# A change to a kernel

A Trainium2 kernel in raw Bass. Each change is traced through the code before it is run; then its result is given, and at the end why.

## The inputs

The reference program's inputs, by name, type and shape:

~~~text
x: float32 [32, 128, 128]
ctx_1024: float32 [32, 77, 128]
mask_BxSxS2_ik0: int32 [32, 128, 77]
mask_1x1xSxS2_ik0: int32 [1, 1, 128, 77]
L0_xattn_Wq: float32 [128, 1024]
L0_xattn_Wk: float32 [128, 1024]
L0_xattn_Wv: float32 [128, 1024]
L0_xattn_Wo: float32 [1024, 128]
L0_ffn_kernel: float32 [128, 128]
L0_ffn_bias: float32 [128]
L0_ffn_a: float32 [128, 16]
L0_ffn_b: float32 [16, 128]
L1_xattn_Wq_w: float32 [128, 128]
L1_xattn_Wq_b: float32 [128]
L1_xattn_Wk_w: float32 [128, 128]
L1_xattn_Wk_b: float32 [128]
L1_xattn_Wv_w: float32 [128, 128]
L1_xattn_Wv_b: float32 [128]
L1_xattn_Wo_w: float32 [128, 128]
L1_xattn_Wo_b: float32 [128]
L1_ffn_w_gate: float32 [512, 128]
L1_ffn_w_up: float32 [512, 128]
L1_ffn_w_down: float32 [128, 512]
~~~

## The kernel

This version passes the check below. Parts that the changes do not touch are left out, as marked.

~~~python
from contextlib import ExitStack
import numpy as np
import concourse.bass as bass
from concourse import mybir
ALU = mybir.AluOpType
ACT = mybir.ActivationFunctionType
F32 = mybir.dt.float32
BF16 = mybir.dt.bfloat16
F32R = mybir.dt.float32r
I32 = mybir.dt.int32
AX = mybir.AxisListType.X
R_ADD = bass.bass_isa.ReduceOp.add
R_MAX = bass.bass_isa.ReduceOp.max
B, S, D, KL = 32, 128, 128, 77
PAIRS = B // 2
H0, DK0 = 16, 64
H1, DK1 = 16, 8
TILES = H0 * DK0 // 128
# ... lines 19 to 22 left out
CROW = 96
FOLD = CROW + H0
# ... lines 25 to 27 left out
def constants():
    def bits(a):
        return (np.asarray(a, np.float32).view(np.uint32) >> 16).astype(np.uint16)
    inv = (1.0 / 10000.0 ** (np.arange(0, DK0, 2, dtype=np.float32) / DK0)).astype(np.float32)
    ang = np.arange(S, dtype=np.float32)[None, :] * inv[(np.arange(128) % DK0) // 2][:, None]
    cos, sin = np.cos(ang).astype(np.float32), np.sin(ang).astype(np.float32)
    sin[0::2] *= -1
    rope = np.stack([cos / 8, sin / 8, cos, sin], 1).astype(np.float32)
    fold0 = np.zeros((FOLD, H0, KL), np.float32)
# ... lines 37 to 47 stand in the diff
        fold1[np.arange(KM), t, o + np.arange(KM)] = 1
        fold1[CROW + h, t, o:o + KM] = -1
        t, o = 8 + h // 8, RPAD * (h % 8)
        fold1[KM + np.arange(KR), t, o + np.arange(KR)] = 1
        fold1[CROW + h, t, o:o + KR] = -1
    rows = np.arange(128)
    blk = (rows[:, None] // DK1 == np.arange(H1)[None, :]).astype(np.float32)
    half = (rows[:, None] // 64 == np.arange(2)[None, :]).astype(np.float32)
# ... lines 56 to 62 stand in the diff
    def __init__(self, engine, sem):
        self.engine, self.sem, self.n, self.base = engine, sem, 0, 0
    def did(self, instruction):
        self.n += 1
        return instruction.then_inc(self.sem, 1)
    def wait(self):
        self.engine.wait_ge(self.sem, self.base + self.n)
    def link(self, instruction):
        self.did(instruction)
        self.wait()
    def enter(self, i, first, per):
        self.before, self.per = self.n, per
# ... lines 75 to 78 left out
def later_weights(nc, ctx, t):
    sb = lambda name, shape, dt: ctx.enter_context(nc.sbuf_tensor(name, shape, dt))
    row = lambda name: t[name].rearrange("(a d) -> a d", a=1).broadcast_to([S, D])
    t["f0"] = dict(w=sb("f0_w", [D, D], F32), lora_a=sb("f0_lora_a", [D, 16], F32),
                   lora_b=sb("f0_lora_b", [16, D], F32), bias=sb("f0_bias", [S, 1, D], F32))
    t["a1"] = dict({n: sb("a1_" + n, [D, D], F32) for n in ("wq", "wk", "wv", "wo")},
                   bq=sb("a1_bq", [D, 1], F32), bk=sb("a1_bk", [D, 1], F32),
                   bv=sb("a1_bv", [S, 1, D], F32), bo=sb("a1_bo", [S, 1, D], F32),
                   fold_w=sb("a1_fold_w", [FOLD, 10, 128], BF16), blocks=sb("a1_blocks", [128, 26], F32),
# ... lines 88 to 100 left out
class FfnWeights:
    def __init__(self, nc, ctx, t):
        sb = lambda name, shape, dt: ctx.enter_context(nc.sbuf_tensor("f0_" + name, shape, dt))
# ... lines 104 to 106 left out
        self.row_max, self.step_max, self.lora_turned, self.lora_sbuf, self.lora_done, self.ready = (
            ctx.enter_context(nc.semaphore("f0_" + n))
# ... lines 109 to 134 left out
        sb = lambda name, shape, dt: ctx.enter_context(nc.sbuf_tensor("s1_" + name, shape, dt))
        sem = lambda name: ctx.enter_context(nc.semaphore("s1_" + name))
        self.nc, self.t = nc, t
        self.am = sb("am", [S, FOLD], BF16)
# ... lines 139 to 146 left out
        vector, am, kept = self.nc.vector, self.am, self.kept
# ... lines 148 to 155 left out
        vector.tensor_scalar(self.kept_row[:], self.t["ident"][:], 0.0, kept[:, 0:1], ALU.mult, ALU.add).then_inc(
            self.masks_ready, 1)
# ... lines 158 to 183 left out
        rows = self.t["x"][:, bass.ds(2 * p, 2), :]
        self.nc.gpsimd.tensor_tensor(rows, rows, bias[:].broadcast_to([S, 2, D]), ALU.add).then_inc(self.bias_added, 1)
class LastFfnFront:
    G = 4
    def __init__(self, nc, ctx, t):
        sb = lambda name, shape, dt: ctx.enter_context(nc.sbuf_tensor("f1_" + name, shape, dt))
        sem = lambda name: ctx.enter_context(nc.semaphore("f1_" + name))
# ... lines 191 to 276 left out
    def round_rows(self, pool, steps, g):
# ... lines 278 to 281 left out
        self.nc.gpsimd.tensor_tensor(self.xt[:], self.xt[:], self.plus_magic[:].broadcast_to([S, self.G, D]),
                                     ALU.add).then_inc(self.xt_ready, 1)
def layer0_attention(nc, ctx, t):
    sb = lambda name, shape, dt: ctx.enter_context(nc.sbuf_tensor("a0_" + name, shape, dt))
    sem = lambda name: ctx.enter_context(nc.semaphore("a0_" + name))
    x = t["x"]
    wq, wk, wv = (sb(n, [128, 1024], F32) for n in ("wq", "wk", "wv"))
# ... lines 289 to 295 stand in the diff
    xhat = sb("xhat", [S, 2, D], F32)
# ... lines 297 to 303 stand in the diff
    kr = [sb(f"kr{i}", [128, TILES, 2, KL], F32) for i in range(2)]
    qb = [sb(f"qb{i}", [128, TILES, 2, S], BF16) for i in range(2)]
    kb = [sb(f"kb{i}", [128, TILES, 2, KL], BF16) for i in range(2)]
# ... lines 307 to 320 stand in the diff
    var = sb("var", [S, 2], F32)
# ... lines 322 to 356 stand in the diff
            slot(2 * p + 1, p, p % 2, 1, True)
        with engine.Fori(1, PAIRS // 2 - 1) as i:
            if steps:
                steps.enter(i, 1, per)
# ... lines 361 to 369 left out
    def more_pre(p):
        return not isinstance(p, int) or p + 2 < PAIRS
    def x_chunk(i):
        rows = slice(B // X_CHUNKS * i, B // X_CHUNKS * (i + 1))
# ... lines 374 to 376 left out
    def _(sp):
        def load(p, P):
            sp.dma_start(ctx_in[P][:], t["ctx"][bass.ds(2 * p, 2)].rearrange("b k d -> k b d")).then_inc(inputs_in[P], 16)
            sp.dma_start(mask_in[P][:], t["mask0"][bass.ds(2 * p, 2)].rearrange("b s k -> s b k")).then_inc(inputs_in[P], 16)
# ... lines 381 to 401 stand in the diff
            sp.wait_ge(a_free[0], a_count(p, 0) + 1)
            load(p + 2, P)
        pairs_loop(sp, slot)
    @block.gpsimd
    def _(pool):
        steps = Steps(pool, pool_step)
# ... lines 408 to 416 stand in the diff
        def rope_turn(p, P, k):
            pool.wait_ge(a_free[Q_TASK[k] % 2], a_count(p, Q_TASK[k]) + 1)
            tv = turned[k % 3][:].rearrange("p (n s) -> p n s", s=S)
            sv = straight[k % 3][:].rearrange("p (n s) -> p n s", s=S)
# ... lines 421 to 440 stand in the diff
    @block.vector
    def _(dve):
        steps = Steps(dve, dve_step)
        def masks(p, P):
            dve.wait_ge(inputs_in[P], 32 * (p // 2) + 32 if isinstance(p, int) else (p - P) * 16 + 32)
# ... lines 446 to 471 left out
        def rope_queries(p, P, k):
            T = Q_TASK[k]
            dve.wait_ge(a_full[T % 2], a_count(p, T) + 1)
            dve.wait_ge(roped, Q_GROUPS * p + max(k - 2, 0))
            pv = pa[T % 2][:]
            steps.did(nc.vector.tensor_tensor(
                straight[k % 3][:].rearrange("p (n s) -> p n s", s=S), pv.rearrange("p (n s) -> p n s", s=S),
                rope[:, 0:1, :].broadcast_to([128, 4, S]), ALU.mult))
            nc.vector.stream_shuffle(turned[k % 3][:], pv,
                                     mask=[lane ^ 1 for lane in range(32)]).then_inc(a_free[T % 2], 1)
        def rope_keys(p, P, k):
# ... lines 483 to 528 stand in the diff
        dve.wait_ge(weights_split, 1)
        nc.vector.tensor_tensor(wq_lo[:], wq[:], wq_hi[:].bitcast(F32), ALU.subtract).then_inc(weights_split, 1)
        split_turned(0)
# ... lines 532 to 535 left out
        nc.vector.tensor_tensor(wv_lo[:], wv[:], wv_hi[:].bitcast(F32), ALU.subtract).then_inc(values_split, 1)
        statistics(1)
        for k in range(2, Q_GROUPS):
            rope_queries(0, 0, k)
# ... lines 540 to 550 stand in the diff
            if j == 0:
# ... lines 552 to 602 stand in the diff
        def transposed(p, P):
            act.wait_ge(a_full[0], a_count(p, 0) + 1)
            nc.scalar.copy(ctxT[:], pa[0][:, 2 * S:2 * S + 2 * KL])
            nc.scalar.copy(ctxT_hi[:], pa[0][:, 2 * S:2 * S + 2 * KL])
            nc.scalar.copy(xT_hi[:], pa[0][:, 0:2 * S]).then_inc(hi_ready, 1)
        def values_in(p, P, v):
            bk = V_TASK[v] % 2
            act.wait_ge(a_full[bk], a_count(p, V_TASK[v]) + 1)
            nc.scalar.copy(vs[P][:, v // 2, 8 * (v % 2):8 * (v % 2) + 8, 0:DK0],
                           pa[bk][0:KL, :].rearrange("p (h d) -> p h d", d=DK0)).then_inc(a_free[bk], 1)
        def cast_queries(p, P, k):
            act.wait_ge(roped, Q_GROUPS * p + k + 1)
            nc.scalar.copy(qb[P][:, 2 * k:2 * k + 2], qr[P][:, 2 * k:2 * k + 2])
        def cast_keys(p, P, k):
            act.wait_ge(k_roped, 3 * p + k + 1)
# ... lines 618 to 643 stand in the diff
        act.wait_ge(weights_in, WEIGHTS)
        nc.scalar.copy(wv_hi[:], wv[:]).then_inc(values_split, 1)
# ... lines 646 to 689 stand in the diff
            pe.wait_ge(xhat_ready, p + 1)
            pe.wait_ge(a_free[0], a_count(p, 0))
            for j in range(2):
                nc.tensor.transpose(pa[0][:, j * S:(j + 1) * S], xhat[:, j, :], t["ident"][:])
# ... lines 694 to 701 left out
        def project_queries(p, ks):
            for k in ks:
                if k == 0:
                    pe.wait_ge(a_free[0], a_count(p, 0) + 1)
                bk = Q_TASK[k] % 2
# ... lines 707 to 711 left out
        def project_keys(p, k):
            T, (lo, hi) = K_TASK[k], K_GROUPS[k]
            pe.wait_ge(a_free[T % 2], a_count(p, T))
            for i in range(hi - lo):
                last = nc.tensor.matmul(pa[T % 2][:, 2 * KL * i:2 * KL * i + 2 * KL],
                                        wk[:, 128 * (lo + i):128 * (lo + i) + 128], ctxT[:], start=True, stop=True)
            last.then_inc(a_full[T % 2], 1)
        def project_values(p, v):
            bk = V_TASK[v] % 2
            pe.wait_ge(ctx_ready, p + 1)
            pe.wait_ge(a_free[bk], a_count(p, V_TASK[v]))
# ... lines 723 to 751 stand in the diff
                pe.wait_ge(s_free[ST_BANK[g]], ST_COUNT[g](b))
            for i in range(4):
                for g in pair:
                    h = ST_HEADS[g][i]
# ... lines 756 to 790 stand in the diff
        pe.wait_ge(weights_split, 2)
        project_queries(0, (0, 1, 2))
        pe.wait_ge(weights_in, WEIGHTS)
# ... lines 794 to 853 stand in the diff
                if more_pre(p):
                    transposes(p + 2, P)
# ... lines 856 to 862 stand in the diff
    sem = lambda name: ctx.enter_context(nc.semaphore("a1_" + name))
    x, bank = t["x"], t["bank"]
    wq, wk, wv, wo, bq, bk, bv, bo, fold_w, blocks = (
        t["a1"][n] for n in ("wq", "wk", "wv", "wo", "bq", "bk", "bv", "bo", "fold_w", "blocks"))
    start = t["start"]
    am, ampad, kept_row, masks_ready = start.am, start.ampad, start.kept_row, start.masks_ready
# ... lines 869 to 887 left out
    fold = sb("fold", [FOLD, S], BF16)
    probs = sb("probs", [128, 10, S], F32)
    rec = sb("rec", [S, H1, 1], F32)
    out_n = sb("out_n", [S, H1, DK1], F32)
    outT = sb("outT", [D, S], F32)
    inputs_in = [sem(f"inputs_in{i}") for i in range(2)]
    setup, mask_turned, kept_turned, fold_set = (sem(n) for n in ("setup", "mask_turned", "kept_turned", "fold_set"))
    stats_ready, rstd_ready, xhat_ready, bias_added = (sem(n) for n in ("stats_ready", "rstd_ready", "xhat_ready", "bias_added"))
    a_full, a_free = [sem(f"a_full{i}") for i in range(2)], [sem(f"a_free{i}") for i in range(2)]
    s_full, s_free = [sem(f"s_full{i}") for i in range(3)], [sem(f"s_free{i}") for i in range(3)]
    m_full, fold_ready, maxima_ready = sem("m_full"), sem("fold_ready"), sem("maxima_ready")
    qk_ready, vals_in, vals_ready = sem("qk_ready"), sem("vals_in"), sem("vals_ready")
    keys_ready, cast_done = [sem(f"keys_ready{j}") for j in range(2)], [sem(f"cast_done{j}") for j in range(2)]
    o_full, o_free = [sem(f"o_full{i}") for i in range(2)], [sem(f"o_free{i}") for i in range(2)]
    dve_step, pool_step = sem("dve_step"), sem("pool_step")
    f_xT_ready, f_product, f_done = (sem(n) for n in ("f_xT_ready", "f_product", "f_done"))
    pa, ps, po, pm = bank[0:2], bank[2:5], bank[5:7], bank[7]
    BLK, HALF, EIGHTH = (blocks[:, 0:16], blocks[:, 16:18], blocks[:, 18:26])
    def pairs_loop(engine, slot, steps=None, per=0):
# ... lines 907 to 920 left out
    def more_pre(p):
        return not (isinstance(p, int) and p + 2 >= PAIRS)
# ... lines 923 to 948 left out
        steps = Steps(pool, pool_step)
# ... lines 950 to 959 left out
        def pre(p):
            pool.wait_ge(stats_ready, p + 1)
            nc.gpsimd.tensor_tensor(rstd[:], var[:], t["minus_half"][:, 0:2], ALU.pow).then_inc(rstd_ready, 1)
            pool.wait_ge(setup, 3)
            pool.wait_ge(xhat_ready, p + 1)
            rows = x[:, bass.ds(2 * p, 2), :]
            nc.gpsimd.tensor_tensor(rows, rows, bo[:].broadcast_to([S, 2, D]), ALU.add).then_inc(bias_added, 1)
# ... lines 967 to 1007 left out
        steps = Steps(dve, dve_step)
# ... lines 1009 to 1043 left out
        def values_in(p):
            dve.wait_ge(a_full[0], 2 * p + 2)
            dve.wait_ge(vals_ready, 2 * p)
            steps.did(nc.vector.tensor_tensor(vtmp[:].rearrange("p j m d -> p (j m) d"),
                                              pa[0][:].rearrange("p (n d) -> p n d", d=D),
                                              bv[:].broadcast_to([128, 4, D]), ALU.add))
            steps.wait()
            nc.vector.nop().then_inc(vals_in, 1)
            nc.vector.nop().then_inc(a_free[0], 1)
        def maxima(b):
            for i in range(2):
                dve.wait_ge(s_full[i], 2 * b + 1)
                steps.did(nc.vector.tensor_reduce(max_m[:, 8 * i:8 * i + 8],
                                                  ps[i][:].rearrange("p (h k) -> p h k", k=KM), AX, ALU.max))
            dve.wait_ge(s_full[2], 2 * b + 1)
            steps.link(nc.vector.tensor_reduce(max_r[:], ps[2][:, 0:256].rearrange("p (h k) -> p h k", k=RPAD), AX, ALU.max))
            nc.vector.tensor_tensor(row_max[:], max_m[:], max_r[:], ALU.max).then_inc(maxima_ready, 1)
        def normalise(b):
            dve.wait_ge(o_full[0], b + 1)
            pv = po[0][:, 0:H1 * (DK1 + 1)].rearrange("p (h d) -> p h d", d=DK1 + 1)
            steps.link(nc.vector.reciprocal(rec[:], pv[:, :, DK1:]))
            nc.vector.tensor_tensor(out_n[:], pv[:, :, 0:DK1], rec[:].broadcast_to([S, H1, DK1]),
                                    ALU.mult).then_inc(o_free[0], 1)
# ... lines 1067 to 1142 left out
        def cast_queries(p, P):
            act.wait_ge(a_free[1], p + 1)
            nc.scalar.copy(q1b[P][:], q1[P][:])
        def cast_keys(p, P, j):
            act.wait_ge(keys_ready[j], p + 1)
            nc.scalar.copy(keysb[P][:, j], keys[P][:, j]).then_inc(cast_done[j], 1)
        def fold_in(b):
            act.wait_ge(m_full, b + 1)
            nc.scalar.copy(fold[CROW:FOLD, :], pm[:].bitcast(BF16)[0:H1, 0:S]).then_inc(fold_ready, 1)
        def exps(b):
            for g in range(3):
                act.wait_ge(s_full[g], 2 * b + 2)
                n = 4 if g < 2 else 2
                nc.scalar.activation(probs[:, 4 * g:4 * g + n, :], ps[g][:, 0:n * S].rearrange("p (t s) -> p t s", s=S),
                                     ACT.Exp).then_inc(s_free[g], 1)
        def turned_out(b):
            act.wait_ge(o_full[1], 2 * b + 1)
            nc.scalar.copy(outT[:], po[1][:, 0:S]).then_inc(o_free[1], 1)
# ... lines 1161 to 1199 left out
        nc.tensor.transpose(pm[:].bitcast(BF16)[0:FOLD, 0:S], am[:], t["identb"][:]).then_inc(mask_turned, 1)
        for j in range(2):
            last = nc.tensor.transpose(pa[0][:, j * S:(j + 1) * S], kept_row[:], t["ident"][:])
# ... lines 1203 to 1209 left out
                nc.tensor.transpose(pa[0][:, j * S:(j + 1) * S], xhat[:, j, :], t["ident"][:])
# ... lines 1211 to 1237 left out
                nc.tensor.matmul(out, t["identb"][:], mask_cols, start=True, stop=False)
# ... lines 1239 to 1243 left out
            nc.tensor.transpose(pm[:].bitcast(BF16)[0:H1, 0:S], row_max[:], t["identb"][:]).then_inc(m_full, 1)
# ... lines 1245 to 1279 left out
        def turn_out(b):
            pe.wait_ge(o_free[0], b + 1)
            pe.wait_ge(o_free[1], 2 * b)
            nc.tensor.transpose(po[1][:, 0:S], out_n[:].rearrange("p h d -> p (h d)"), t["ident"][:]).then_inc(o_full[1], 1)
# ... lines 1284 to 1289 left out
                last = nc.tensor.transpose(pm[:, j * S:(j + 1) * S], start.xhat[:, j, :], t["ident"][:])
# ... lines 1291 to 1339 left out
def layer1_ffn(nc, ctx, t):
    sb = lambda name, shape, dt: ctx.enter_context(nc.sbuf_tensor("f1_" + name, shape, dt))
    sem = lambda name: ctx.enter_context(nc.semaphore("f1_" + name))
    x, bank = t["x"], t["bank"]
# ... lines 1344 to 1360 left out
        sem(n) for n in ("gate_full", "up_full", "silu_ready", "h_free", "hid_scaled", "ht_ready", "h_turned",
                         "hqT_ready", "y_full", "y_free"))
    pX, pH, pG, pU, pY = bank[0], bank[1:3], bank[3:5], bank[5:7], bank[7]
    def units_loop(engine, slot, steps=None, per=0):
# ... lines 1365 to 1394 left out
        steps = Steps(pool, pool_step)
# ... lines 1396 to 1408 left out
        steps = Steps(dve, dve_step)
# ... lines 1410 to 1495 left out
    def _(pe):
# ... lines 1497 to 1501 left out
                last = nc.tensor.transpose(pX[:, S * j:S * j + S], xt[:, j, :], t["ident"][:])
# ... lines 1503 to 1517 left out
                    last = nc.tensor.transpose(pH[e][:, S * c:S * c + S], ht[:, e, S * c:S * c + S], t["ident"][:])
# ... lines 1519 to 1531 left out
        def slot(g, u, h, half):
# ... lines 1533 to 1543 left out
def build(nc, t):
    with ExitStack() as top:
        sb = lambda name, shape, dt: top.enter_context(nc.sbuf_tensor(name, shape, dt))
        t["x"] = sb("x_all", [S, B, D], F32)
# ... lines 1548 to 1554 stand in the diff
        t["ffn_weights"] = FfnWeights(nc, top, t)
        t["start"] = Layer1Start(nc, top, t)
        t["front"] = LastFfnFront(nc, top, t)
# ... lines 1558 to 1568 left out
def kernel(**inputs):
    import concourse.bacc as bacc
    from concourse.bass_utils import run_bass_kernel_spmd
    nc = bacc.Bacc("TRN2", target_bir_lowering=False, num_devices=1)
    arrays, t = {}, {}
    named = {INPUTS[n]: np.ascontiguousarray(a) for n, a in inputs.items()}
# ... lines 1575 to 1581 stand in the diff
    return run_bass_kernel_spmd(nc, [arrays], core_ids=[0]).results[0]["out"]
~~~

## The check

Each version is built for the chip and then run in the instruction-level simulator with its race detector on. The run must end, and the outputs must be finite and agree with the reference within bounds. A version can fail by a data race, a semaphore race, a deadlock, NaN or inf, wrong values, a read of memory that it has not written, or a refusal by the build. The simulator fills memory that was never written with NaN and refuses most reads of bytes that still belong to an earlier tile.

## Change 1, to the kernel above

~~~diff
--- before.py
+++ after.py
@@ -37,11 +37,6 @@
     for h in range(H0):
         fold0[np.arange(KL), h, np.arange(KL)] = 1
         fold0[CROW + h, h, :] = -1
-    sel = np.zeros((80, TILES, 128), np.float32)
-    for t in range(TILES):
-        for part in range(3):
-            for e in range(2):
-                sel[32 * part + 8 * (t // 4) + 4 * e + t % 4, t, 64 * e:64 * e + 64] = 1
     fold1 = np.zeros((FOLD, 10, 128), np.float32)
     for h in range(H1):
         t, o = h // 2, 64 * (h % 2)
@@ -56,7 +51,7 @@
     eighth = ((rows[:, None] // RPAD == np.arange(8)[None, :]) & (rows[:, None] % RPAD < KR)).astype(np.float32)
     return {
         "c_rope": rope, "c_id": np.eye(128, dtype=np.float32), "c_idb": bits(np.eye(128)),
-        "c_fold0": bits(fold0), "c_sel": bits(sel), "c_fold1": bits(fold1),
+        "c_fold0": bits(fold0), "c_fold1": bits(fold1),
         "c_blocks": np.concatenate([blk, half, eighth], 1),
     }
 class Steps:
@@ -289,7 +284,6 @@
     wo = sb("wo", [128, TILES, D], F32)
     rope = sb("rope", [128, 4, S], F32)
     fold_w = sb("fold_w", [FOLD, H0, KL], BF16)
-    sel = sb("sel", [80, TILES, 128], BF16)
     ctx_in = [sb(f"ctx_in{i}", [KL, 2, D], F32) for i in range(2)]
     mask_in = [sb(f"mask_in{i}", [S, 2, KL], I32) for i in range(2)]
     am = [sb(f"am{i}", [S, 2, FOLD], BF16) for i in range(2)]
@@ -297,7 +291,8 @@
     wq_hi, wq_lo, wv_hi, wv_lo = (sb(n, [128, 1024], F32R) for n in ("wq_hi", "wq_lo", "wv_hi", "wv_lo"))
     xT_hi, xT_lo = sb("xT_hi", [D, 2 * S], F32R), sb("xT_lo", [D, 2 * S], F32R)
     ctxT, ctxT_hi, ctxT_lo = sb("ctxT", [D, 2 * KL], F32), sb("ctxT_hi", [D, 2 * KL], F32R), sb("ctxT_lo", [D, 2 * KL], F32R)
-    k_turned, k_straight = sb("k_turned", [128, 462], F32), sb("k_straight", [128, 462], F32)
+    k_turned = [sb(f"k_turned{i}", [128, 462], F32) for i in range(2)]
+    k_straight = [sb(f"k_straight{i}", [128, 462], F32) for i in range(2)]
     turned = [sb(f"turned{i}", [128, 512], F32) for i in range(3)]
     straight = [sb(f"straight{i}", [128, 512], F32) for i in range(3)]
     qr = [sb(f"qr{i}", [128, TILES, 2, S], F32) for i in range(2)]
@@ -307,14 +302,9 @@
     vs = [sb(f"vs{i}", [KL, 2, H0, DK0 + 1], F32) for i in range(2)]
     fold = sb("fold", [FOLD, S], BF16)
     probs = sb("probs", [KL, H0, S], F32)
-    oT = sb("oT", [128, TILES, S], F32)
+    rec = sb("rec", [S, H0, 1], F32)
+    out_n = sb("out_n", [S, H0, DK0], F32)
     oTn = sb("oTn", [128, TILES, S], F32)
-    sum_row = sb("sum_row", [DK0 + 1, H0, S], F32)
-    sums = sb("sums", [H0, S], F32)
-    rec = sb("rec", [H0, S], F32)
-    rest = sb("rest", [H0, S], F32)
-    rec2 = sb("rec2", [H0, S], BF16)
-    rec_parts = sb("rec_parts", [80, S], BF16)
     st6 = sb("st6", [S, 2, 6], F32)
     mv = sb("mv", [S, 2, 2], F32)
     kept = sb("kept", [S, 2], F32)
@@ -322,35 +312,37 @@
     rstd = sb("rstd", [S, 2], F32)
     scale = sb("scale", [S, 2], F32)
     bank = t["bank"]
-    pa, ps, po, pm = bank[0:2], bank[2:5], bank[5:7], bank[7]
+    pa, ps, po = bank[0:2], bank[2:5], bank[5:8]
     first_weights_in, weights_in, inputs_in = sem("first_weights_in"), sem("weights_in"), [sem(f"inputs_in{i}") for i in range(2)]
-    WEIGHTS = 16 * 5
+    WEIGHTS = 16 * 4
     x_first_in, x_in = sem("x_first_in"), sem("x_in")
-    sums_in = sem("sums_in")
     setup = sem("setup")
     stats_ready, rstd_ready, xhat_ready = sem("stats_ready"), sem("rstd_ready"), sem("xhat_ready")
     a_full, a_free = [sem(f"a_full{i}") for i in range(2)], [sem(f"a_free{i}") for i in range(2)]
     s_full, s_free = [sem(f"s_full{i}") for i in range(3)], [sem(f"s_free{i}") for i in range(3)]
-    o_full, o_free = [sem(f"o_full{i}") for i in range(2)], [sem(f"o_free{i}") for i in range(2)]
-    m_full, fold_ready, last_maxima = sem("m_full"), sem("fold_ready"), sem("last_maxima")
-    roped, k_roped, cast_done, rec_ready = sem("roped"), sem("k_roped"), sem("cast_done"), sem("rec_ready")
+    values_full, normalised, turned_full, turned_in, out_full, out_added = (
+        sem(n) for n in ("values_full", "normalised", "turned_full", "turned_in", "out_full", "out_added"))
+    roped, k_roped, cast_done = sem("roped"), sem("k_roped"), sem("cast_done")
     weights_split, values_split, hi_ready, ctx_ready = (sem(n) for n in ("weights_split", "values_split", "hi_ready", "ctx_ready"))
     dve_step, pool_step = sem("dve_step"), sem("pool_step")
     a_count = lambda p, k: 6 * p + k // 2
     X_CHUNKS = 8
-    Q_TASK, K_TASK, V_TASK = (1, 2, 3, 5), (6, 7, 9), (4, 8, 10, 11)
+    Q_TASK, K_TASK, V_TASK = (1, 2, 3, 5), (6, 7, 8), (4, 9, 10, 11)
     Q_GROUPS = len(Q_TASK)
     K_GROUPS = ((0, 3), (3, 6), (6, 8))
-    SM_BANK = (ps[1], ps[2], ps[0], pm)
-    SM_FULL, SM_FREE = (s_full[1], s_full[2], s_full[0], m_full), (s_free[1], s_free[2], s_free[0], last_maxima)
-    SM_COUNT = (lambda b: 2 * b, lambda b: 2 * b, lambda b: 3 * b, lambda b: 2 * b)
+    SM_BANK = (1, 2, 0)
+    SM_COUNT = (lambda b: 2 * b, lambda b: 2 * b, lambda b: 4 * b)
+    SM_HEADS = ((0, 2, 4, 6, 8, 10), (1, 3, 5, 7, 9, 11), (12, 14, 13, 15))
+    SM_ORDER = ((2, 0), (1, 0), (2, 1), (1, 1), (0, 0), (1, 2), (0, 1), (1, 3), (0, 2), (1, 4), (0, 3), (1, 5),
+                (0, 4), (2, 2), (0, 5), (2, 3))
+    FOLD_COUNT = lambda b: 4 * b + 1
     ST_BANK = (0, 1, 2, 0)
-    ST_COUNT = (lambda b: 3 * b + 1, lambda b: 2 * b + 1, lambda b: 2 * b + 1, lambda b: 3 * b + 2)
-    SM_HEADS = ((0, 2, 4, 6, 8, 10), (1, 3, 5, 7, 9, 11), (12, 14), (13, 15))
+    ST_COUNT = (lambda b: 4 * b + 2, lambda b: 2 * b + 1, lambda b: 2 * b + 1, lambda b: 4 * b + 3)
     ST_HEADS = ((0, 2, 4, 6), (1, 3, 5, 7), (8, 10, 12, 14), (9, 11, 13, 15))
-    PV_COUNT = (lambda b: 3 * b, lambda b: 4 * b, lambda b: 3 * b + 1, lambda b: 4 * b + 1)
-    R_COUNT = (lambda b: 3 * b + 2, lambda b: 4 * b + 2)
-    OUT_COUNT = lambda b: 4 * b + 3
+    PROBS_SLOT = {h: 4 * g + i for g in range(4) for i, h in enumerate(ST_HEADS[g])}
+    PV_HEADS = (range(0, 6), range(6, 12), range(12, 16))
+    PV_GROUPS = ((0, 1), (2, 3), ())
+    VW = DK0 + 1
     def pairs_loop(engine, slot, steps=None, per=0):
         for p in (0, 1):
             slot(2 * p, p, p % 2, 0, True)
@@ -381,21 +373,16 @@
         load(0, 0)
         for dst, src in ((wq[:], t["Wq0"]), (rope[:], t["c_rope"])):
             sp.dma_start(dst, src).then_inc(first_weights_in, 16)
-        for dst, src in ((wk[:], t["Wk0"]), (wv[:], t["Wv0"]), (wo[:], t["Wo0"].rearrange("(t p) n -> p t n", p=128)), (fold_w[:], t["c_fold0"]),
-                         (sel[:], t["c_sel"])):
+        for dst, src in ((wk[:], t["Wk0"]), (wv[:], t["Wv0"]), (wo[:], t["Wo0"].rearrange("(t p) n -> p t n", p=128)), (fold_w[:], t["c_fold0"])):
             sp.dma_start(dst, src).then_inc(weights_in, 16)
         load(1, 1)
         for i in range(1, X_CHUNKS):
             sp.dma_start(*x_chunk(i)).then_inc(x_in, 16)
         for dst, src in t["later_loads"]:
             sp.dma_start(dst, src).then_inc(t["later_in"], 16)
-        def sums_turn(b):
-            sp.wait_ge(o_free[1], PV_COUNT[3](b) + 1)
-            sp.dma_start(sums[:], sum_row[DK0:DK0 + 1, :, :]).then_inc(sums_in, 16)
         def slot(b, p, P, j, more):
             if j == 0 and more:
                 load_next(p, P)
-            sums_turn(b)
         def load_next(p, P):
             if isinstance(p, int) and p + 2 >= PAIRS:
                 return
@@ -408,9 +395,8 @@
         for i in range(2):
             nc.gpsimd.memset(am[i][:, :, KL:CROW], 0.0).then_inc(setup, 1)
             nc.gpsimd.memset(vs[i][:, :, :, DK0:DK0 + 1], 1.0).then_inc(setup, 1)
-        nc.gpsimd.memset(rec_parts[:], 0.0).then_inc(setup, 1)
         nc.gpsimd.memset(t["minus_half"][:], -0.5).then_inc(setup, 1)
-        pool.wait_ge(setup, 6)
+        pool.wait_ge(setup, 5)
         def pre(p):
             pool.wait_ge(stats_ready, p + 1)
             nc.gpsimd.tensor_tensor(rstd[:], var[:], t["minus_half"][:, 0:2], ALU.pow).then_inc(rstd_ready, 1)
@@ -421,20 +407,35 @@
             steps.link(nc.gpsimd.tensor_tensor(tv, tv, rope[:, 1:2, :].broadcast_to([128, 4, S]), ALU.mult))
             nc.gpsimd.tensor_tensor(qr[P][:, 2 * k:2 * k + 2, :, :].rearrange("p t j s -> p (t j) s"), sv, tv,
                                     ALU.add).then_inc(roped, 1)
+        def rope_keys(p, P, k):
+            lo, hi = K_GROUPS[k]
+            n = 2 * (hi - lo)
+            pool.wait_ge(a_free[K_TASK[k] % 2], a_count(p, K_TASK[k]) + 1)
+            tv = k_turned[k % 2][:, 0:n * KL].rearrange("p (n s) -> p n s", s=KL)
+            steps.link(nc.gpsimd.tensor_tensor(tv, tv, rope[:, 3:4, 0:KL].broadcast_to([128, n, KL]), ALU.mult))
+            nc.gpsimd.tensor_tensor(kr[P][:, lo:hi, :, :].rearrange("p t j s -> p (t j s)"), k_straight[k % 2][:, 0:n * KL],
+                                    k_turned[k % 2][:, 0:n * KL], ALU.add).then_inc(k_roped, 1)
         pre(0)
         for k in range(Q_GROUPS):
             rope_turn(0, 0, k)
             if k == 1:
                 pre(1)
+        for k in range(3):
+            rope_keys(0, 0, k)
         def slot(b, p, P, j, more):
-            if j == 0 and more:
-                rope_turn(p + 1, 1 - P, 0)
-            if j == 0 and more_pre(p):
-                pre(p + 2)
-            if j == 0 and more:
-                for k in range(1, Q_GROUPS):
-                    rope_turn(p + 1, 1 - P, k)
-        pairs_loop(pool, slot, steps, 8)
+            if j == 0:
+                if more:
+                    rope_turn(p + 1, 1 - P, 0)
+                    rope_turn(p + 1, 1 - P, 1)
+                if more_pre(p):
+                    pre(p + 2)
+                if more:
+                    rope_turn(p + 1, 1 - P, 2)
+            elif more:
+                rope_turn(p + 1, 1 - P, 3)
+                for k in range(3):
+                    rope_keys(p + 1, 1 - P, k)
+        pairs_loop(pool, slot, steps, 14)
         t["start"].deviation(pool, 0)
         t["ffn_weights"].pool(pool)
         t["start"].bias(pool, 0, t["f0"]["bias"], (t["later_in"], t["later_all"]))
@@ -483,46 +484,41 @@
             T, (lo, hi) = K_TASK[k], K_GROUPS[k]
             n = 2 * (hi - lo)
             dve.wait_ge(a_full[T % 2], a_count(p, T) + 1)
-            dve.wait_ge(k_roped, 3 * p + k)
+            dve.wait_ge(k_roped, 3 * p + max(k - 1, 0))
             pv = pa[T % 2][:, 0:n * KL]
-            tv = k_turned[:, 0:n * KL].rearrange("p (n s) -> p n s", s=KL)
-            sv = k_straight[:, 0:n * KL].rearrange("p (n s) -> p n s", s=KL)
+            sv = k_straight[k % 2][:, 0:n * KL].rearrange("p (n s) -> p n s", s=KL)
             steps.did(nc.vector.tensor_tensor(sv, pv.rearrange("p (n s) -> p n s", s=KL),
                                               rope[:, 2:3, 0:KL].broadcast_to([128, n, KL]), ALU.mult))
-            nc.vector.stream_shuffle(k_turned[:, 0:n * KL], pv,
+            nc.vector.stream_shuffle(k_turned[k % 2][:, 0:n * KL], pv,
                                      mask=[lane ^ 1 for lane in range(32)]).then_inc(a_free[T % 2], 1)
-            dve.wait_ge(a_free[T % 2], a_count(p, T) + 1)
-            steps.did(nc.vector.tensor_tensor(tv, tv, rope[:, 3:4, 0:KL].broadcast_to([128, n, KL]), ALU.mult))
-        def keys_roped(P, k):
-            lo, hi = K_GROUPS[k]
-            n = 2 * (hi - lo) * KL
-            steps.wait()
-            nc.vector.tensor_tensor(kr[P][:, lo:hi, :, :].rearrange("p t j s -> p (t j s)"), k_straight[:, 0:n],
-                                    k_turned[:, 0:n], ALU.add).then_inc(k_roped, 1)
-        def maxima(b, P, j, m):
-            dve.wait_ge(SM_FULL[m], SM_COUNT[m](b) + 1)
-            n, first = len(SM_HEADS[m]), CROW + SM_HEADS[m][0]
-            nc.vector.tensor_reduce(am[P][:, j, first:first + 2 * n - 1:2],
-                                    SM_BANK[m][:, 0:n * KL].rearrange("p (h k) -> p h k", k=KL),
-                                    AX, ALU.max).then_inc(SM_FREE[m], 1)
-        def reciprocals(b):
-            dve.wait_ge(sums_in, 16 * b + 16)
-            steps.link(nc.vector.reciprocal(rec[:], sums[:]))
-            steps.link(nc.vector.tensor_copy(rec_parts[0:H0, :], rec[:]))
-            steps.link(nc.vector.tensor_tensor(rest[:], rec[:], rec_parts[0:H0, :], ALU.subtract))
-            steps.did(nc.vector.tensor_copy(rec_parts[32:32 + H0, :], rest[:]))
-            steps.link(nc.vector.tensor_copy(rec2[:], rest[:]))
-            nc.vector.tensor_tensor(rec_parts[64:64 + H0, :], rest[:], rec2[:], ALU.subtract).then_inc(rec_ready, 1)
+        def maxima(b, P, j):
+            for m in range(3):
+                bk = SM_BANK[m]
+                dve.wait_ge(s_full[bk], SM_COUNT[m](b) + 1)
+                n, first = len(SM_HEADS[m]), CROW + SM_HEADS[m][0]
+                if m < 2:
+                    rows = am[P][:, j, first:first + 2 * n - 1:2]
+                else:
+                    rows = am[P][:, j, first:first + 4].rearrange("p (i e) -> p e i", e=2)
+                nc.vector.tensor_reduce(rows, ps[bk][:, 0:n * KL].rearrange("p (h k) -> p h k", k=KL),
+                                        AX, ALU.max).then_inc(s_free[bk], 1)
         def normalise(b):
-            for r in range(2):
-                dve.wait_ge(o_full[r], R_COUNT[r](b) + 1)
-                nc.vector.tensor_tensor(oTn[:, 4 * r:4 * r + 4, :], po[r][:].rearrange("p (t s) -> p t s", s=S),
-                                        oT[:, 4 * r:4 * r + 4, :], ALU.mult).then_inc(o_free[r], 1)
+            dve.wait_ge(values_full, 2 * b + 1)
+            pv = t["bank56"][:].rearrange("p (r z) -> p r z", r=2)[:, :, 0:6 * VW].rearrange("p r (h d) -> p r h d", d=VW)
+            steps.link(nc.vector.reciprocal(rec[:, 0:12, :].rearrange("p (r h) a -> p r h a", r=2), pv[:, :, :, DK0:]))
+            nc.vector.tensor_tensor(out_n[:, 0:12, :].rearrange("p (r h) d -> p r h d", r=2), pv[:, :, :, 0:DK0],
+                                    rec[:, 0:12, :].rearrange("p (r h) a -> p r h a", r=2).broadcast_to([S, 2, 6, DK0]),
+                                    ALU.mult).then_inc(normalised, 1)
+            dve.wait_ge(values_full, 2 * b + 2)
+            pv = po[2][:, 0:4 * VW].rearrange("p (h d) -> p h d", d=VW)
+            steps.link(nc.vector.reciprocal(rec[:, 12:16, :], pv[:, :, DK0:]))
+            nc.vector.tensor_tensor(out_n[:, 12:16, :], pv[:, :, 0:DK0], rec[:, 12:16, :].broadcast_to([S, 4, DK0]),
+                                    ALU.mult).then_inc(normalised, 1)
         def residual(b):
-            dve.wait_ge(o_full[1], OUT_COUNT(b) + 1)
-            nc.vector.tensor_tensor(x[:, b, :], po[1][:, 0:D], x[:, b, :], ALU.add).then_inc(o_free[1], 1)
+            dve.wait_ge(out_full, b + 1)
+            nc.vector.tensor_tensor(x[:, b, :], po[2][:, 0:D], x[:, b, :], ALU.add).then_inc(out_added, 1)
         dve.wait_ge(x_first_in, 16)
-        dve.wait_ge(setup, 6)
+        dve.wait_ge(setup, 5)
         masks(0, 0)
         statistics(0)
         normalised_rows(0)
@@ -540,11 +536,9 @@
         masks(1, 1)
         for k in range(3):
             rope_keys(0, 0, k)
-            keys_roped(0, k)
             if k == 0:
                 normalised_rows(1)
-        for m in range(4):
-            maxima(0, 0, 0, m)
+        maxima(0, 0, 0)
         dve.wait_ge(x_in, 16 * (X_CHUNKS - 1))
         def slot(b, p, P, j, more):
             first = isinstance(b, int) and b == 0
@@ -552,51 +546,39 @@
                 if more:
                     split_turned(p + 1)
                 if not first:
-                    reciprocals(b - 1)
                     normalise(b - 1)
-                for m in range(4):
-                    maxima(b + 1, P, 1, m)
                 if more:
                     rope_queries(p + 1, 1 - P, 0)
+                    rope_queries(p + 1, 1 - P, 1)
+                maxima(b + 1, P, 1)
                 if not first:
                     residual(b - 1)
                 if more_pre(p):
                     statistics(p + 2)
                 if more:
-                    rope_queries(p + 1, 1 - P, 1)
                     rope_queries(p + 1, 1 - P, 2)
                 if more_pre(p):
                     masks(p + 2, P)
+            else:
+                normalise(b - 1)
                 if more:
                     rope_queries(p + 1, 1 - P, 3)
-            else:
-                reciprocals(b - 1)
-                if more:
-                    rope_keys(p + 1, 1 - P, 0)
-                normalise(b - 1)
-                if more:
-                    keys_roped(1 - P, 0)
-                    rope_keys(p + 1, 1 - P, 1)
-                    keys_roped(1 - P, 1)
+                    for k in range(3):
+                        rope_keys(p + 1, 1 - P, k)
                 residual(b - 1)
-                if more:
-                    rope_keys(p + 1, 1 - P, 2)
-                    keys_roped(1 - P, 2)
                 if more_pre(p):
                     normalised_rows(p + 2)
                 if more:
-                    for m in range(4):
-                        maxima(b + 1, 1 - P, 0, m)
+                    maxima(b + 1, 1 - P, 0)
             if isinstance(p, int) and p == PAIRS - 1:
                 if j == 0:
                     t["start"].masks(dve, steps)
                 else:
                     t["start"].statistics(steps, 0)
-        pairs_loop(dve, slot, steps, 60)
+        pairs_loop(dve, slot, steps, 42)
+        normalise(B - 1)
         t["ffn_weights"].dve(dve, steps, pa[0])
         t["start"].rows(dve, steps, 0)
-        reciprocals(B - 1)
-        normalise(B - 1)
         residual(B - 1)
     @block.scalar
     def _(act):
@@ -618,26 +600,23 @@
             lo, hi = K_GROUPS[k]
             nc.scalar.copy(kb[P][:, lo:hi], kr[P][:, lo:hi]).then_inc(cast_done, 1)
         def fold_in(b):
-            act.wait_ge(m_full, 2 * b + 2)
-            nc.scalar.copy(fold[:], pm[:].bitcast(BF16)[0:FOLD, 0:S]).then_inc(fold_ready, 1)
+            act.wait_ge(s_full[0], FOLD_COUNT(b) + 1)
+            nc.scalar.copy(fold[:], ps[0][:].bitcast(BF16)[0:FOLD, 0:S]).then_inc(s_free[0], 1)
         def exps(b, gs):
             for g in gs:
                 act.wait_ge(s_full[ST_BANK[g]], ST_COUNT[g](b) + 1)
                 nc.scalar.activation(probs[:, 4 * g:4 * g + 4, :],
                                      ps[ST_BANK[g]][0:KL, :].rearrange("p (h s) -> p h s", s=S),
                                      ACT.Exp).then_inc(s_free[ST_BANK[g]], 1)
-        def values_out(b, gs):
-            for g in gs:
-                act.wait_ge(o_full[g % 2], PV_COUNT[g](b) + 1)
-                e, tile = 64 * (g % 2), 4 * (g // 2)
-                nc.scalar.copy(oT[e:e + 64, tile:tile + 4, :],
-                               po[g % 2][0:DK0, :].rearrange("p (t s) -> p t s", s=S))
-                nc.scalar.copy(sum_row[DK0:DK0 + 1, 4 * g:4 * g + 4, :],
-                               po[g % 2][DK0:DK0 + 1, :].rearrange("p (h s) -> p h s", s=S)).then_inc(o_free[g % 2], 1)
+        def turned_out(b):
+            for r in range(2):
+                act.wait_ge(turned_full, 2 * b + r + 1)
+                nc.scalar.copy(oTn[:, 4 * r:4 * r + 4, :],
+                               po[r][:].rearrange("p (t s) -> p t s", s=S)).then_inc(turned_in, 1)
         act.dma_start(*x_chunk(0)).then_inc(x_first_in, 16)
         act.dma_start(t["ident"][:], t["c_id"]).then_inc(t["ids_in"], 16)
         act.dma_start(t["identb"][:], t["c_idb"]).then_inc(t["ids_in"], 16)
-        act.wait_ge(setup, 6)
+        act.wait_ge(setup, 5)
         act.wait_ge(first_weights_in, 32)
         nc.scalar.copy(wq_hi[:], wq[:]).then_inc(weights_split, 1)
         transposed(0, 0)
@@ -646,44 +625,40 @@
         values_in(0, 0, 0)
         for k in range(Q_GROUPS):
             cast_queries(0, 0, k)
-        values_in(0, 0, 1)
         for k in range(3):
             cast_keys(0, 0, k)
-        values_in(0, 0, 2)
-        values_in(0, 0, 3)
+        for v in range(1, 4):
+            values_in(0, 0, v)
         fold_in(0)
         def slot(b, p, P, j, more):
+            first = isinstance(b, int) and b == 0
             if j == 0:
                 if more:
                     transposed(p + 1, 1 - P)
                 exps(b, range(4))
-                values_out(b, (0, 1))
+                if not first:
+                    turned_out(b - 1)
+                if more:
+                    cast_queries(p + 1, 1 - P, 0)
                 fold_in(b + 1)
-                values_out(b, (2, 3))
-                if more:
+                if more:
+                    cast_queries(p + 1, 1 - P, 1)
                     values_in(p + 1, 1 - P, 0)
-                    cast_queries(p + 1, 1 - P, 0)
-                    cast_queries(p + 1, 1 - P, 1)
-            elif more:
-                exps(b, (0,))
-                cast_queries(p + 1, 1 - P, 2)
-                exps(b, (1, 2, 3))
-                cast_queries(p + 1, 1 - P, 3)
-                cast_keys(p + 1, 1 - P, 0)
-                values_in(p + 1, 1 - P, 1)
-                cast_keys(p + 1, 1 - P, 1)
-                values_out(b, (0,))
-                cast_keys(p + 1, 1 - P, 2)
-                values_out(b, (1,))
-                values_in(p + 1, 1 - P, 2)
-                values_out(b, (2,))
-                fold_in(b + 1)
-                values_out(b, (3,))
-                values_in(p + 1, 1 - P, 3)
             else:
                 exps(b, range(4))
-                values_out(b, range(4))
+                turned_out(b - 1)
+                if more:
+                    cast_queries(p + 1, 1 - P, 2)
+                    cast_queries(p + 1, 1 - P, 3)
+                    cast_keys(p + 1, 1 - P, 0)
+                    values_in(p + 1, 1 - P, 1)
+                    cast_keys(p + 1, 1 - P, 1)
+                    cast_keys(p + 1, 1 - P, 2)
+                    values_in(p + 1, 1 - P, 2)
+                    fold_in(b + 1)
+                    values_in(p + 1, 1 - P, 3)
         pairs_loop(act, slot)
+        turned_out(B - 1)
     @block.tensor
     def _(pe):
         def transposes(p, P):
@@ -723,29 +698,25 @@
             rows, cols = slice(KL * (v // 2), KL * (v // 2) + KL), slice(512 * (v % 2), 512 * (v % 2) + 512)
             split_product(pa[bk][0:KL, :], ctxT_hi[:, rows], ctxT_lo[:, rows], wv_hi[:, cols],
                           wv_lo[:, cols]).then_inc(a_full[bk], 1)
-        def score_maxima(b, P, j, half):
-            pair = (2 * half, 2 * half + 1)
-            for m in pair:
-                if m < 3:
-                    pe.wait_ge(SM_FREE[m], SM_COUNT[m](b))
-                else:
-                    pe.wait_ge(fold_ready, b)
-                n = len(SM_HEADS[m])
-                nc.tensor.matmul(SM_BANK[m][:, 0:n * KL].rearrange("p (h k) -> p h k", k=KL), t["identb"][:],
+        def score_maxima(b, P, j):
+            for m in (2, 0, 1):
+                bk, n = SM_BANK[m], len(SM_HEADS[m])
+                pe.wait_ge(s_free[bk], SM_COUNT[m](b))
+                nc.tensor.matmul(ps[bk][:, 0:n * KL].rearrange("p (h k) -> p h k", k=KL), t["identb"][:],
                                  am[P][:, j:j + 1, 0:KL].broadcast_to([S, n, KL]), start=True, stop=False,
                                  skip_group_check=True)
-            for i in range(len(SM_HEADS[pair[0]])):
-                for m in pair:
-                    h = SM_HEADS[m][i]
-                    e = 64 * (h % 2)
-                    last = nc.tensor.matmul(SM_BANK[m][:, i * KL:i * KL + KL], qb[P][e:e + 64, h // 2, j, :],
-                                            kb[P][e:e + 64, h // 2, j, :], start=False, stop=True,
-                                            skip_group_check=True)
-                    if i == len(SM_HEADS[m]) - 1:
-                        last.then_inc(SM_FULL[m], 1)
+            for m, i in SM_ORDER:
+                h = SM_HEADS[m][i]
+                e = 64 * (h % 2)
+                last = nc.tensor.matmul(ps[SM_BANK[m]][:, i * KL:i * KL + KL], qb[P][e:e + 64, h // 2, j, :],
+                                        kb[P][e:e + 64, h // 2, j, :], start=False, stop=True, skip_group_check=True)
+                if i == len(SM_HEADS[m]) - 1:
+                    last.then_inc(s_full[SM_BANK[m]], 1)
         def turn_maxima(b, P, j):
-            pe.wait_ge(last_maxima, b + 1)
-            nc.tensor.transpose(pm[:].bitcast(BF16)[0:FOLD, 0:S], am[P][:, j, :], t["identb"][:]).then_inc(m_full, 1)
+            pe.wait_ge(s_free[1], SM_COUNT[0](b) + 1)
+            pe.wait_ge(s_free[2], SM_COUNT[1](b) + 1)
+            pe.wait_ge(s_free[0], FOLD_COUNT(b))
+            nc.tensor.transpose(ps[0][:].bitcast(BF16)[0:FOLD, 0:S], am[P][:, j, :], t["identb"][:]).then_inc(s_full[0], 1)
         def scores(b, P, j, half):
             pair = (2 * half, 2 * half + 1)
             for g in pair:
@@ -756,35 +727,37 @@
                     e = 64 * (h % 2)
                     nc.tensor.matmul(ps[ST_BANK[g]][0:KL, i * S:(i + 1) * S], kr[P][e:e + 64, h // 2, j, :],
                                      qr[P][e:e + 64, h // 2, j, :], start=i == 0, stop=False, skip_group_check=True)
-            if half == 0:
-                pe.wait_ge(fold_ready, b + 1)
             for g in pair:
                 for i, h in enumerate(ST_HEADS[g]):
                     last = nc.tensor.matmul(ps[ST_BANK[g]][0:KL, i * S:(i + 1) * S], fold_w[:, h, :], fold[:],
                                             start=False, stop=True, skip_group_check=True)
                 last.then_inc(s_full[ST_BANK[g]], 1)
-        def values(b, P, j, gs):
-            for g in gs:
+        def values(b, P, j, r):
+            for g in PV_GROUPS[r]:
                 pe.wait_ge(s_free[ST_BANK[g]], ST_COUNT[g](b) + 1)
-                pe.wait_ge(o_free[g % 2], PV_COUNT[g](b))
-                for i, h in enumerate(ST_HEADS[g]):
-                    last = nc.tensor.matmul(po[g % 2][0:DK0 + 1, i * S:(i + 1) * S], vs[P][:, j, h, :],
-                                            probs[:, 4 * g + i, :], start=True, stop=True)
-                last.then_inc(o_full[g % 2], 1)
-        def factors(b):
-            pe.wait_ge(rec_ready, b + 1)
-            for r in range(2):
-                pe.wait_ge(o_free[r], R_COUNT[r](b))
-                for i in range(4):
-                    last = nc.tensor.matmul(po[r][:, i * S:(i + 1) * S], sel[:, 4 * r + i, :], rec_parts[:],
-                                            start=True, stop=True)
-                last.then_inc(o_full[r], 1)
+            if r == 2 and not (isinstance(b, int) and b == 0):
+                pe.wait_ge(out_added, b)
+            for i, h in enumerate(PV_HEADS[r]):
+                last = nc.tensor.matmul(po[r][:, VW * i:VW * (i + 1)], probs[:, PROBS_SLOT[h], :], vs[P][:, j, h, :],
+                                        start=True, stop=True)
+            if r > 0:
+                last.then_inc(values_full, 1)
+        def turn_out(b):
+            for i in range(TILES):
+                if i == 0:
+                    pe.wait_ge(normalised, 2 * b + 1)
+                if i == 6:
+                    pe.wait_ge(normalised, 2 * b + 2)
+                last = nc.tensor.transpose(po[i // 4][:, i % 4 * S:(i % 4 + 1) * S],
+                                           out_n[:, 2 * i:2 * i + 2, :].rearrange("p h d -> p (h d)"), t["ident"][:])
+                if i % 4 == 3:
+                    last.then_inc(turned_full, 1)
         def out_projection(b):
-            pe.wait_ge(o_free[0], R_COUNT[0](b) + 1)
-            pe.wait_ge(o_free[1], R_COUNT[1](b) + 1)
             for i in range(TILES):
-                last = nc.tensor.matmul(po[1][:, 0:D], oTn[:, i, :], wo[:, i, :], start=i == 0, stop=i == TILES - 1)
-            last.then_inc(o_full[1], 1)
+                if i % 4 == 0:
+                    pe.wait_ge(turned_in, 2 * b + i // 4 + 1)
+                last = nc.tensor.matmul(po[2][:, 0:D], oTn[:, i, :], wo[:, i, :], start=i == 0, stop=i == TILES - 1)
+            last.then_inc(out_full, 1)
         pe.wait_ge(t["ids_in"], 32)
         pe.wait_ge(inputs_in[0], 32)
         transposes(0, 0)
@@ -794,60 +767,57 @@
         pe.wait_ge(values_split, 2)
         project_values(0, 0)
         project_queries(0, (3,))
-        project_keys(0, 0)
-        project_keys(0, 1)
-        project_values(0, 1)
-        project_keys(0, 2)
-        project_values(0, 2)
-        project_values(0, 3)
+        for k in range(3):
+            project_keys(0, k)
+        for v in range(1, 4):
+            project_values(0, v)
         pe.wait_ge(cast_done, 3)
-        for half in range(2):
-            score_maxima(0, 0, 0, half)
+        score_maxima(0, 0, 0)
         turn_maxima(0, 0, 0)
         transposes(1, 1)
         def slot(b, p, P, j, more):
             first = isinstance(b, int) and b == 0
-            scores(b, P, j, 0)
-            if j == 1 and more:
-                project_keys(p + 1, 0)
             if j == 0:
+                scores(b, P, j, 0)
                 if more:
                     project_queries(p + 1, (0,))
                 scores(b, P, j, 1)
                 if not first:
-                    factors(b - 1)
-                score_maxima(b + 1, P, 1, 0)
-                score_maxima(b + 1, P, 1, 1)
+                    turn_out(b - 1)
                 if more:
                     project_queries(p + 1, (1,))
+                score_maxima(b + 1, P, 1)
                 if not first:
                     out_projection(b - 1)
-                values(b, P, j, (0, 1))
                 turn_maxima(b + 1, P, 1)
+                values(b, P, j, 0)
                 if more:
                     project_queries(p + 1, (2,))
-                values(b, P, j, (2, 3))
+                values(b, P, j, 1)
                 if more:
                     project_values(p + 1, 0)
+                values(b, P, j, 2)
+                if more:
                     project_queries(p + 1, (3,))
             else:
-                factors(b - 1)
+                scores(b, P, j, 0)
+                if more:
+                    project_keys(p + 1, 0)
                 scores(b, P, j, 1)
+                turn_out(b - 1)
                 if more:
                     project_keys(p + 1, 1)
+                    project_keys(p + 1, 2)
                     project_values(p + 1, 1)
                 out_projection(b - 1)
-                if more:
-                    project_keys(p + 1, 2)
-                values(b, P, j, (0, 1))
+                values(b, P, j, 0)
                 if more:
                     project_values(p + 1, 2)
-                values(b, P, j, (2,))
+                values(b, P, j, 1)
                 if more:
                     pe.wait_ge(cast_done, 3 * p + 6)
-                    for half in range(2):
-                        score_maxima(b + 1, 1 - P, 0, half)
-                values(b, P, j, (3,))
+                    score_maxima(b + 1, 1 - P, 0)
+                values(b, P, j, 2)
                 if more:
                     project_values(p + 1, 3)
                     turn_maxima(b + 1, 1 - P, 0)
@@ -856,7 +826,7 @@
         pairs_loop(pe, slot)
         pe.wait_ge(a_free[0], a_count(PAIRS, 0))
         t["ffn_weights"].pe(pe, pa[0])
-        factors(B - 1)
+        turn_out(B - 1)
         out_projection(B - 1)
 def layer1_attention(nc, ctx, t):
     sb = lambda name, shape, dt: ctx.enter_context(nc.sbuf_tensor("a1_" + name, shape, dt))
@@ -1548,7 +1518,10 @@
         t["ident"] = sb("ident", [128, 128], F32)
         t["identb"] = sb("identb", [128, 128], BF16)
         t["minus_half"] = sb("minus_half", [S, 4], F32)
-        t["bank"] = [top.enter_context(nc.psum_tensor(f"bank{i}", [128, 512], F32)) for i in range(8)]
+        single = [top.enter_context(nc.psum_tensor(f"bank{i}", [128, 512], F32)) for i in range(5)]
+        t["bank56"] = top.enter_context(nc.psum_tensor("bank56", [128, 1024], F32))
+        single.append(top.enter_context(nc.psum_tensor("bank7", [128, 512], F32)))
+        t["bank"] = [*single[0:5], t["bank56"][:, 0:512], t["bank56"][:, 512:1024], single[5]]
         t["ids_in"] = top.enter_context(nc.semaphore("ids_in"))
         t["x_out"] = top.enter_context(nc.semaphore("x_out"))
         later_weights(nc, top, t)
@@ -1575,7 +1548,7 @@
     for name, a in {**named, **constants()}.items():
         arrays["in_" + name] = a
         t[name] = nc.dram_tensor("in_" + name, a.shape, mybir.dt.from_np(a.dtype), kind="ExternalInput").ap()
-    for name in ("c_idb", "c_fold0", "c_sel", "c_fold1"):
+    for name in ("c_idb", "c_fold0", "c_fold1"):
         t[name] = t[name].bitcast(BF16)
     t["out"] = nc.dram_tensor("out", (B, S, D), F32, kind="ExternalOutput").ap()
     build(nc, t)
~~~

### Trace

1. The diff, in order.
 - `c_sel`, `sel`, and its load go; `WEIGHTS` becomes 16*4.
 - `k_turned`/`k_straight` become two buffers.
 - `oT`, `sum_row`, `sums`, `rest`, `rec2`, `rec_parts` go; `rec` becomes [S,16,1] and `out_n` is new.
 - `po` becomes banks 5 to 7 and `pm` goes; `o_full`/`o_free`/`m_full` and others give way to six new semaphores.
 - Task, count and head tables change.
 - SP drops `sums_turn`; Pool gains `rope_keys` (per 14).
 - DVE gets new `rope_keys`, `maxima`, `normalise`, `residual` (per 42).
 - ACT gets `fold_in` on ps[0] and `turned_out`.
 - PE gets new `score_maxima`, `turn_maxima`, `values`, `turn_out`, `out_projection` and slot order.
 - Banks 5 and 6 become halves of one `bank56`.

2. Constants. Pool memsets: two am, two vs, one minus_half, so `setup` reaches 5, matching every wait. Weight loads are wk, wv, wo, fold_w: 4*16. SBUF shrinks: out go 2048+4096+8192 and more, in come 3696+4096+64. PSUM: five singles, one of 4 KiB, one single: 16 KiB, with `bank56` starting at 10 KiB, a bank edge.

3. Step counts. DVE old: reciprocals 5 per slot, so 10 per pair, queries 4, keys 6; 60/2=30 leaves 10 for unprinted helpers. New: normalise 2 per slot = 4, queries 4, keys 3, plus 10 = 21, twice is 42. Pool: 4 turns + 3 keys = 7, twice is 14. Both agree.

4. Bank ps[0] now serves four uses per batch. PE order is maxima m=2 (wait s_free[0]>=4b), fold transpose (4b+1), group 0 (4b+2), group 3 (4b+3). Frees come from `maxima`, `fold_in`, and two `exps`, each gated by s_full at 4b+1, 4b+2, 4b+3, 4b+4. For b=0: 0,1,2,3; b=1: 4..7. PE issues scores(b) before score_maxima(b+1). Two engines raise s_free[0], but each raise follows a full that waited for the previous free, so no two can be swapped. Banks 3 and 4 alternate at 2b and 2b+1.

5. Is `fold` ready once `fold_ready` is gone? Group 0 waits 4b+2, which is `fold_in(b)`'s increment. Its overwrite by fold_in(b+1) waits for a transpose after scores(b) on PE; the Trainium skill's TensorE page says matmuls complete in program order.

6. `SM_HEADS[2] = (12, 14, 13, 15)` puts e=0 and e=64 row tiles into one bank, and the skill's PSUM page warns that different row tiles must not write a bank at once. `SM_ORDER` puts (2,0),(2,1) in positions 0 and 2, and (2,2),(2,3) in 13 and 15. Between (2,1) and (2,2) stand ten matmuls in both row tiles on other banks; (1,1) to (1,5) occupy the upper row tile itself. With in-order start and end, (2,1) has finished before (2,2) starts. The collision does not arise.

7. The output of `maxima` m=2: columns 108..111 viewed as (e,i) give 12,14,13,15, matching the bank order. The output is [S,2,2] against a reduced [S,4]: four elements each, but the shapes differ. Whether the builder compares shapes rather than counts is not printed; this remains a small build risk.

8. Value path. `values` r=0 and r=1 fill 6*65=390 columns, r=2 260. r=0 waits for groups 0,1 (heads 0..7); r=1 for groups 2,3. `values_full` is 2b+1 after r=1 and 2b+2 after r=2. `normalise(b)` reads banks 5 and 6, then 7. `turn_out(b)` writes banks 5,6 only after `normalised`>=2b+1, and i=6 (heads 12,13) waits 2b+2. ACT copies bank 5 after i=3 and bank 6 after i=7. `out_projection(b)` writes bank 7 after normalised 2b+2, and waits turned_in 2b+1 and 2b+2. values(b+1,0) and (b+1,1) follow out_projection(b) on PE, so both ACT reads are over; values(b+1,2) waits out_added>=b+1, residual(b)'s count. No bank conflict.

9. Operands of `normalise`: one PSUM input each, DVE, three free dims (512,65,1 steps); the skill says one instruction may read several PSUM banks on TRN2. `steps.link` closes the rec read. `out_n` reuse: normalise(b+1) waits values(b+1), issued after turn_out(b). `probs` reuse: exps(b+1) waits scores(b+1), after values(b). Tile i holds heads 2i, 2i+1, as `wo`'s "(t p)" wants.

10. Keys. K_TASK (6,7,8) and V_TASK (4,9,10,11) match PE order 6,7,8,9,10,11 at startup and in slots. Buffers k%2: k=2 waits k_roped>=3p+1 (k=0 done); k=0 and k=1 wait 3p. Does Pool see `k_straight`? It waits on a_free from the shuffle issued after the multiply on DVE, whose queue the skill calls strict FIFO; the next operation does not start until the pipe empties, while the Pool wait is on the later operation's completion. Pool's own in-place product is linked before the add. `kr[1-P]` was last read by scores(2p-1), long before the PE projection that gates it.

11. Does masks(p+2,P) overwrite am[P] under the transpose of b+1? It follows rope_queries(2), whose projection PE issues after turn_maxima(b+1). That closes it.

12. Deadlock, odd slot. PE: scores, K0, scores, turn_out(b-1), K1, K2, V1, out_projection, values 0, V2, values 1, score_maxima, values 2, V3, turn_maxima, transposes(p+2). DVE: normalise(b-1), Q3, keys, residual(b-1), rows, maxima. K1 needs Q3 freed, after a normalise fed by the previous slot. ACT casts keys before its `fold_in`, so cast_done>=3p+6 comes; V3 needs only V1 freed, already before fold_in. Even slot: residual follows DVE's maxima(b+1), as out_projection follows score_maxima; Pool's `pre(p+2)` comes after turns 0 and 1, and Q2 after statistics. No cycle. Startup: normalised_rows(1) needs pre(1), before Pool's keys.

13. Tail: b=31 runs normalise(31) right after the loop, then PE turn_out, ACT turned_out, residual. `more` false skips projections on every engine alike. Layer 1 indexes bank views with `[:...]`; those printed stay valid on a slice.

14. The riskiest new access is banks 5 to 7 shared by values, transposes and projection, closed by `normalised`, `turned_in` and `out_added`. What is left is builder strictness in step 7. The forecast is a pass.

Verdict before the run: it passes the check (chance of passing: 80 in 100).

### Result

The version failed with a data race.

~~~text
PsumBankConflict: PSUM bank conflict (core 0): PE WRITE(bank2) and the earlier PE WRITE(bank2) both use PSUM bank 2, partitions 0-31, and nothing orders them: the earlier instruction is PE instruction #54 and engine PE is only synchronized with PE instructions through #42. PSUM collision: two Tensor Engine matmuls from different row tiles (stationary operands at SBUF partitions 0 and 64, tiling mode 64x128) write the same PSUM bank quadrant (partitions 0-127 and 0-127) without ordering. The PE array runs different row tiles of one tiling mode concurrently; on trn2 this is NRT error 1004 (PSUM_COLLISION) at 4 or more fp32 columns per matmul and silently wrong sums at 1-2 columns.
Prior Instruction I-1727 :  PE Matmult out=[dt.float32@bank2_set+77:[[512, 128], [1, 77]]] in=[dt.bfloat16@a0_kb0_set+1078:[[1232, 64], [1, 77]], dt.bfloat16@a0_qb0_set+1792:[[2048, 64], [1, 128]]] start_tensor_calc=False stop_tensor_calc=True tile_size=(64, 128) tile_position=(0, 0) 
Current Instruction I-1738 :  PE Matmult out=[dt.float32@bank2_set+154:[[512, 128], [1, 77]]] in=[dt.bfloat16@a0_kb0_set+79772:[[1232, 64], [1, 77]], dt.bfloat16@a0_qb0_set+132608:[[2048, 64], [1, 128]]] start_tensor_calc=False stop_tensor_calc=True tile_size=(64, 128) tile_position=(64, 0) 
~~~

## Trying a fix

Step 6 saw this pair and wrongly dismissed it. I-1727 writes bank 2, which is `ps[0]`, at +77: `(2, 1)`, head 14, row tile 0. I-1738 writes +154: `(2, 2)`, head 13, row tile 64. The third entry of the new `SM_HEADS` puts both row tiles into one bank; before, heads 13 and 15 had `pm`. `SM_ORDER` sets ten matmuls between the two, but issue distance is no synchronisation: the earlier write is PE #54, and PE is synchronised with itself only through #42. A repair must make `(2, 2)` wait for the completion of `(2, 1)`, which also covers `(2, 0)` in the same row tile. Moving heads fails: seven scores need 539 columns of a bank's 512. The other maxima and score groups each keep to one row tile.

~~~diff
--- before.py
+++ after.py
@@ -324,4 +324,5 @@
         sem(n) for n in ("values_full", "normalised", "turned_full", "turned_in", "out_full", "out_added"))
     roped, k_roped, cast_done = sem("roped"), sem("k_roped"), sem("cast_done")
+    low_done = sem("low_done")
     weights_split, values_split, hi_ready, ctx_ready = (sem(n) for n in ("weights_split", "values_split", "hi_ready", "ctx_ready"))
     dve_step, pool_step = sem("dve_step"), sem("pool_step")
@@ -709,8 +710,12 @@
                 h = SM_HEADS[m][i]
                 e = 64 * (h % 2)
+                if (m, i) == (2, 2):
+                    pe.wait_ge(low_done, b + 1)
                 last = nc.tensor.matmul(ps[SM_BANK[m]][:, i * KL:i * KL + KL], qb[P][e:e + 64, h // 2, j, :],
                                         kb[P][e:e + 64, h // 2, j, :], start=False, stop=True, skip_group_check=True)
                 if i == len(SM_HEADS[m]) - 1:
                     last.then_inc(s_full[SM_BANK[m]], 1)
+                if (m, i) == (2, 1):
+                    last.then_inc(low_done, 1)
         def turn_maxima(b, P, j):
             pe.wait_ge(s_free[1], SM_COUNT[0](b) + 1)
~~~

Each `score_maxima(b)` raises `low_done` once, at `(2, 1)`, and waits for `b + 1` before `(2, 2)`, so the upper row tile enters bank 2 only after the lower one has finished. The increment precedes its wait on PE, so no deadlock arises, and the next increment follows the wait. One semaphore is added where the change removed more than it added. The remaining risk is a later fault in the rewritten loop that this early stop hid; recounted waits show none. Chance of passing: 85 in 100.

The patched version passed the check.

The run confirms that a wait on the completion of `(2, 1)` removes the reported conflict, and no second fault showed; the patched version was not run on a chip. The patch cures the fault: the order it adds lies between exactly the two row tiles that share the bank. It gives up only the freedom of `(2, 2)`, and of what PE issues behind it, to start while `(2, 1)` still runs. The change keeps its layout and order, and no other printed place needs the same mending.

## Why change 1 failed

The deciding rule is in the message and on the Trainium skill's PSUM page: row tiles of one tiling mode run concurrently, and software must synchronise writes from different ones into one bank. Before the change, each group of `SM_HEADS` kept to one row tile and had a bank to itself within `score_maxima`, so no wait was needed between these writes.

A true overlap would harm a chip: 77 columns exceed the threshold for the error. Whether ten intervening matmuls leave any overlap was not run, so that is unclear.

The trace in hindsight. Step 6 reached the exact place and closed it wrongly: "With in-order start and end, (2,1) has finished before (2,2) starts." In-order ends put the end of (2,1) no later than the end of (2,2); they say nothing about the start of (2,2). The TensorE page that gives this order also shows different row tiles overlapping.

The five matmuls in the upper tile were taken as a fence, but spacing does not order two writes. The PSUM page that step 6 itself cited leaves the ordering to software, and the printed `score_maxima` loop has no wait between the two. That was enough to forecast a race.

Step 10 also leaned on the DVE pipe emptying before the next operation. The skill says that this drain is not a data-visibility fence. The wait on the shuffle's completion carries the argument only through in-order completion on that queue. No run reported a fault there.

Step 7's build doubt did not come true: the kernel built, and the patched version passes. Step 14 carried step 6's error on: it called banks 5 to 7 the riskiest access and left only the build doubt open, while the fault lay in bank 2.

To carry over. When matmuls from different row tiles of one tiling mode (operands that start at different SBUF partitions, here 0 and 64) write the same quadrant of one PSUM bank, look for a semaphore wait, direct or through another engine, or an explicit drain on PE, that puts the second tile's first write after the completion of the first tile's last; PE program order and intervening matmuls do not count.
